# A change to a kernel

A Trainium2 kernel in raw Bass. Each change is traced through the code before it is run; then its result is given, and at the end why.

## The inputs

The reference program's inputs, by name, type and shape:

~~~text
x: float32 [6250, 256]
src: int32 [200000]
dst: int32 [200000]
edge_attr_64: float32 [200000, 64]
edge_weight: float32 [200000]
L0_gnn_weight: float32 [256, 256]
L0_gnn_attn_l: float32 [4, 64]
L0_gnn_attn_r: float32 [4, 64]
L1_gnn_ln_g: float32 [256]
L1_gnn_ln_b: float32 [256]
L1_gnn_Wq: float32 [256, 256]
L1_gnn_bq: float32 [256]
L1_gnn_Wk: float32 [256, 256]
L1_gnn_bk: float32 [256]
L1_gnn_Wv: float32 [256, 256]
L1_gnn_bv: float32 [256]
L1_gnn_Wo: float32 [256, 256]
L1_gnn_bo: float32 [256]
L1_gnn_Wdk: float32 [256, 64]
L1_gnn_bdk: float32 [256]
L1_gnn_Wdv: float32 [256, 64]
L1_gnn_bdv: float32 [256]
~~~

## The kernel

This version passes the check below. Parts that the changes do not touch are left out, as marked.

~~~python
import math
from contextlib import ExitStack
import concourse.bass as bass
from concourse import mybir
P = 128
F32 = mybir.dt.float32
F32R = mybir.dt.float32r
BF16 = mybir.dt.bfloat16
I32 = mybir.dt.int32
U32 = mybir.dt.uint32
ALU = mybir.AluOpType
ACT = mybir.ActivationFunctionType
AX = mybir.AxisListType
EPS = 1e-5
SLOPE = 0.01
CUTOFF = 5.0
H = 256
HEADS = 4
DH = H // HEADS
# ... lines 20 to 28 left out
             "tiles": (LOT, LOT), "tiles_before": (0, LOT)}
    def __init__(self, eng, name, kinds):
        self.eng, self.kinds = eng, kinds.split()
        self.now, self.next, self.after, self.now16, self.next16, self.tiles, self.tiles_before = (
            eng.alloc_register(f"{name}_{x}") if x in self.kinds else None
            for x in ("now", "next", "after", "now16", "next16", "tiles", "tiles_before"))
# ... lines 35 to 40 left out
                 "tiles": self.tiles, "tiles_before": self.tiles_before}
        return [(every[kind], kind) for kind in self.kinds]
    def tile(self, j):
        return self.eng.snap(self.tiles, min_val=LOT) + (j + 1)
# ... lines 45 to 55 left out
def gnn_kernel(nc, x, src_tiles, dst_tiles, edge_weight_tiles, src_first, dst_first, attr_groups, n_edges,
               weight, attn_l, attn_r, ln_g, ln_b, wqkv_t, bqkv, wo_t, bo, wd_t, bd, out):
    N = x.shape[0]
    BLOCKS = src_tiles.shape[1] // BLOCK_TILES
    TILES = -(-N // (P * LOT)) * LOT
    NP = TILES * P
    assert NP >= N + P, "a window that starts at the last node stays in the tables"
    LOTS = TILES // LOT
    FULL, REST = N // P, N % P
    TAB = H + 2 * HEADS
    MASKED = BLOCKS * BLOCK - n_edges
    xt_tab = nc.dram_tensor("xt_tab", (NP, TAB), F32, kind="Internal").ap()
    q_tab = nc.dram_tensor("q_tab", (NP, 2 * H), F32, kind="Internal").ap()
    kv_tab = nc.dram_tensor("kv_tab", (NP, 2 * H), F32, kind="Internal").ap()
    sum_tab = nc.dram_tensor("sum_tab", (NP, H), F32, kind="Internal").ap()
    with ExitStack() as top:
        def keep(name, shape, dt):
            return top.enter_context(nc.sbuf_tensor(name, shape, dt))
        x_sb = keep("x_sb", [P, TILES, H], F32)
# ... lines 75 to 79 left out
        bias_qkv = keep("bias_qkv", [P, 3 * H], F32)
# ... lines 81 to 84 left out
        first_idx = keep("first_idx", [P, 2, TILES], I32)
        window_f = keep("window_f", [P, BLOCKS], F32)
        walk = keep("walk", [P, 2, BLOCKS], I32)
        total = keep("total", [P, 1], I32)
        wd_hi_lo = keep("wd_hi_lo", [P, 2 * H], F32R)
        wd_bias = keep("wd_bias", [P, 2 * H], F32R)
        with nc.cleanup_on_exit(), ExitStack() as ctx:
            def sb(name, shape, dt):
                return ctx.enter_context(nc.sbuf_tensor(name, shape, dt))
            def psum(name, shape, dt):
                return ctx.enter_context(nc.psum_tensor(name, shape, dt))
            def sem(name):
                return nc.alloc_semaphore(name=name)
# ... lines 98 to 136 left out
            turned, turned_copied, projected, projected_copied, out_free = (
                sem(n) for n in ("turned", "turned_copied", "projected", "projected_copied", "out_free"))
            with nc.Block() as block:
                @block.sync
                def _(sp):
# ... lines 142 to 161 left out
                def _(pool):
# ... lines 163 to 189 left out
                    for j in range(LOT):
                        first = ((LOTS - 1) * LOT + j) * P
                        if first < N:
                            rows = min(P, N - first)
                            load(slice(first, first + rows), j, rows)
                @block.scalar
                def _(act):
# ... lines 197 to 203 left out
                    act.dma_start(first_idx[:, 1, :], dst_first).then_inc(small_landed, 16)
# ... lines 205 to 209 left out
                    act.dma_start(bd_raw[64:65, :], bd.unsqueeze(0)).then_inc(wd_landed, 16)
                    act.dma_start(bd_raw[96:97, :], bd.unsqueeze(0)).then_inc(wd_landed, 16)
                    act.dma_start(x_sb[:, 0:FULL, :], x[0:FULL * P, :].rearrange("(i p) c -> p i c", p=P)).then_inc(x_landed, 16)
                    act.wait_ge(pad_zero, 1)
                    act.dma_start(x_sb[0:REST, FULL, :], x[FULL * P:N, :]).then_inc(x_landed, 16)
                    turn = Turns(act, "act_project", "tiles tiles_before")
                    act.sem_inc(turned_copied, LOT)
                    nc.scalar.preload_act_table(ACT.Sin)
                    with act.Fori(0, LOTS):
                        for j in range(LOT):
                            act.wait_ge(turned, turn.tile(j))
                            wait_slot(act, projected, j, turn)
                            nc.scalar.copy(x_t[:, j % 2, :], turned_ps[:, j % 2, 0:H]).then_inc(turned_copied, 1)
                        turn.step()
                    act.wait_ge(wd_landed, 64)
                    nc.scalar.copy(wd_hi_lo[:], wd_raw[:]).then_inc(wd_rounded, 1)
                    nc.scalar.copy(wd_bias[0:R, :], wd_raw[0:R, :]).then_inc(wd_rounded, 1)
                    nc.scalar.copy(wd_bias[R:P, :], bd_raw[R:P, :]).then_inc(wd_rounded, 1)
                    act.wait_ge(angle_ready, 1)
                    nc.scalar.activation(phase[:], wrapped[:], ACT.Sin, bias=half_pi[:], scale=-math.pi / CUTOFF).then_inc(sine_ready, 1)
# ... lines 230 to 232 left out
                def _(pe):
                    pe.wait_ge(ident_ready, 2)
                    turn = Turns(pe, "pe_project", "now16 tiles tiles_before")
                    pe.sem_inc(turned, LOT)
                    pe.sem_inc(projected, LOT)
                    def turn_tile(j, lands):
                        if lands:
                            pe.wait_ge(landed[j], turn.now16)
                        wait_slot(pe, turned_copied, j, turn)
                        for k in range(2):
                            last = nc.tensor.transpose(turned_ps[:, j % 2, k * P:(k + 1) * P], x_in[:, j, k * P:(k + 1) * P], ident[:])
                        last.then_inc(turned, 1)
                    def lot_products(lands):
                        turn_tile(0, lands[0])
                        for j in range(LOT):
                            if j + 1 < LOT:
                                turn_tile(j + 1, lands[j + 1])
                            pe.wait_ge(turned_copied, turn.tile(j))
# ... lines 251 to 266 left out
                def _(dve):
# ... lines 268 to 285 left out
                    nc.vector.tensor_copy(b_wide[:], ln_cols[:, 1, :].unsqueeze(2).broadcast_to([P, 2, P])).then_inc(b_ready, 1)
# ... lines 287 to 289 left out
                    nc.vector.tensor_reduce(ends[:, 1, :], by_block, AX.X, ALU.max).then_inc(ends_ready, 1)
                    then(nc.vector.tensor_reduce(ends[:, 0, :], by_block, AX.X, ALU.min))
                    nc.vector.tensor_scalar(ends[:, 0, :], ends[:, 0, :], -1.0, None, ALU.mult).then_inc(ends_ready, 1)
# ... lines 293 to 305 left out
                    nc.vector.scalar_tensor_tensor(out=wrapped[:], in0=wrapped[:], scalar=-1.0, in1=wrapped[:], op0=ALU.mult, op1=ALU.max).then_inc(angle_ready, 1)
# ... lines 307 to 309 left out
                    for k in range(2):
                        nc.vector.tensor_scalar(wqkv[:, k, :], wqkv[:, k, :], ln_cols[:, 0, k:k + 1], None, ALU.mult)
                    dve.wait_ge(all_ready, 1)
                    nc.vector.tensor_scalar(window_f[:], all_ends[:, 0, :], -1.0, None, ALU.mult)
                    then(nc.vector.tensor_tensor(spread[:], all_ends[:, 1, :], all_ends[:, 0, :], ALU.add))
# ... lines 315 to 317 left out
                    nc.vector.tensor_scalar(walk[:, 0, :], spread_i[:], 1, None, ALU.add)
                    then(nc.vector.tensor_copy(spread[:], spread_i[:]))
                    then(nc.vector.tensor_reduce(further[:], spread[:], AX.X, ALU.add))
                    nc.vector.tensor_scalar(total[:], further[:], float(BLOCKS), None, ALU.add)
                    dve.wait_ge(iota_ready, 2)
                    nc.vector.tensor_copy(steps[:], steps_i[:])
                    nc.vector.tensor_copy(iota[:], iota_i[:].unsqueeze(2).broadcast_to([P, P, GROUP]))
                    turn = Turns(dve, "dve_project", "tiles tiles_before")
# ... lines 326 to 333 left out
                    nc.vector.tensor_tensor(wd_hi_lo[R:P, :], wd_raw[R:P, :], wd_hi_lo[R:P, :], ALU.subtract)
                    nc.vector.tensor_tensor(wd_bias[96:97, :], bd_raw[96:97, :], wd_bias[96:97, :], ALU.subtract)
                    dve.wait_ge(sine_ready, 1)
                    then(nc.vector.tensor_scalar(phase[:], phase[:], -0.5, 0.5, ALU.mult, ALU.add))
                    nc.vector.tensor_tensor(cut[:], cut[:], phase[:], ALU.mult)
        layer0(nc, dict(
            x_sb=x_sb, ident=ident, wqkv=wqkv, bias_qkv=bias_qkv, first_idx=first_idx,
            xt_tab=xt_tab, q_tab=q_tab, kv_tab=kv_tab, sum_tab=sum_tab, TILES=TILES, TAB=TAB))
        edge_stage(nc, dict(
            ident_bf=ident_bf, iota=iota, steps=steps, src_tiles=src_tiles, dst_f=dst_f, cut=cut, window_f=window_f, walk=walk, total=total,
            wd_hi_lo=wd_hi_lo, wd_bias=wd_bias, q_tab=q_tab, kv_tab=kv_tab, sum_tab=sum_tab, attr_groups=attr_groups,
            NP=NP, N=N, BLOCKS=BLOCKS))
        output_stage(nc, dict(
            x_sb=x_sb, ident=ident, wo=wo, bo_rep=bo_rep, sum_tab=sum_tab, out=out, TILES=TILES, LOTS=LOTS, N=N))
def wait_slot(eng, group, j, turn):
    if j >= 2:
        eng.wait_ge(group, turn.tile(j - 2))
    else:
        eng.wait_ge(group, turn.tile_before(LOT - 2 + j))
class Scope:
    def __init__(self, nc, ctx, prefix):
        self.nc, self.ctx, self.prefix = nc, ctx, prefix
    def sb(self, name, shape, dt):
        return self.ctx.enter_context(self.nc.sbuf_tensor(self.prefix + name, shape, dt))
    def psum(self, name, shape, dt):
        return self.ctx.enter_context(self.nc.psum_tensor(self.prefix + name, shape, dt))
    def sem(self, name):
        return self.nc.alloc_semaphore(name=self.prefix + name)
    def sems(self, name, n):
        return [self.sem(f"{name}{j}") for j in range(n)]
def layer0(nc, shared):
# ... lines 365 to 372 stand in the diff
    with nc.cleanup_on_exit(), ExitStack() as ctx:
        scope = Scope(nc, ctx, "l0_")
        sb, psum, sem, sems = scope.sb, scope.psum, scope.sem, scope.sems
        by_src = sb("by_src", [P, RING, TAB], F32)
        by_dst = sb("by_dst", [P, RING, TAB], F32)
        score = sb("score", [P, 2, C, HEADS], F32)
        leaky = sb("leaky", [P, 2, C, HEADS], F32)
        top_score = sb("top_score", [P, 2, C], F32)
        prob = sb("prob", [P, 2, C, HEADS], F32)
        total = sb("total", [P, 2, C], F32)
# ... lines 383 to 436 stand in the diff
                for k in range(TILES // LOT):
# ... lines 438 to 450 stand in the diff
                def turn_tile(t):
                    pe.wait_ge(normed_ready, t + 1)
                    if t >= 2:
                        pe.wait_ge(turned_copied, t - 1)
                    for k in range(2):
                        last = nc.tensor.transpose(turned_ps[:, t % 2, k * P:(k + 1) * P], normed[:, t % RING, k * P:(k + 1) * P], ident[:])
                    last.then_inc(turned, 1)
                turn_tile(0)
                turn_tile(1)
                pe.wait_ge(rows_ready, 1)
                for t in range(TILES):
                    if t + 2 < TILES:
# ... lines 463 to 477 stand in the diff
                    last.then_inc(kv_done, 1)
            @block.scalar
            def _(act):
                def copy_turned(t):
                    act.wait_ge(turned, t + 1)
                    if t >= SLOTS:
# ... lines 484 to 646 stand in the diff
                dve.wait_ge(rows_zero, 1)
# ... lines 648 to 678 stand in the diff
        self.eng, self.kinds = eng, kinds.split()
        self.cur, self.prev, self.prev2, self.now16, self.next16, self.now32, self.late32 = (
            eng.alloc_register(f"{name}_{x}") if x in self.kinds else None
            for x in ("cur", "prev", "prev2", "now16", "next16", "now32", "late32"))
        for register, kind in self.registers():
            eng.reg_mov(register, self.KINDS[kind][0])
    def registers(self):
        every = {"cur": self.cur, "prev": self.prev, "prev2": self.prev2, "now16": self.now16, "next16": self.next16,
                 "now32": self.now32, "late32": self.late32}
        return [(every[kind], kind) for kind in self.kinds]
    def of(self, c, lag):
        return self.cur if c >= lag else self.prev
    def of_last(self, c, lag):
        assert c >= lag
        return self.prev
    def before(self, c, lag):
        return self.prev if c >= lag else self.prev2
    def step(self):
        for register, kind in self.registers():
            self.eng.reg_add(register, register, self.KINDS[kind][1])
def edge_stage(nc, shared):
    ident_bf, iota, steps, src_tiles, dst_f, cut, window_f, walk, total, wd_hi_lo, wd_bias = (
        shared[n] for n in ("ident_bf", "iota", "steps", "src_tiles", "dst_f", "cut", "window_f", "walk", "total", "wd_hi_lo", "wd_bias"))
    q_tab, kv_tab, sum_tab, attr_groups, NP, N, BLOCKS = (
        shared[n] for n in ("q_tab", "kv_tab", "sum_tab", "attr_groups", "NP", "N", "BLOCKS"))
    G = GROUP
    GROUPS = BLOCK_TILES // G
    HALF = BLOCK_TILES // 2
    with nc.cleanup_on_exit(), ExitStack() as ctx:
        scope = Scope(nc, ctx, "e_")
        sb, psum, sem, sems = scope.sb, scope.psum, scope.sem, scope.sems
# ... lines 710 to 725 left out
        prior = sb("prior", [P, H], F32)
        gate_ps = psum("gate_ps", [P, G, 2 * H], F32)
        q_ps = psum("q_ps", [P, G, H], F32)
        hot_ps = psum("hot_ps", [P, 2 * G, P], BF16)
        sum_ps = psum("sum_ps", [P, 2 * H], F32)
        attr_landed, idx_landed, q_landed = sems("attr_landed", GROUPS), sems("idx_landed", 2), sem("q_landed")
        kv_landed = [sems(f"kv_landed{i}_", 2) for i in range(GROUPS)]
        stored, prior_landed, all_stored = sem("stored"), sem("prior_landed"), sem("all_stored")
        high_ready, low_ready, hot_ready, turned, hot_t_ready = (
            sems(n, GROUPS) for n in ("high_ready", "low_ready", "hot_ready", "turned", "hot_t_ready"))
        gate_done, silu_ready, q_done, gated_ready, dotted, weighed_ready = (
            [sems(f"{n}{i}_", 2) for i in range(GROUPS)]
            for n in ("gate_done", "silu_ready", "q_done", "gated_ready", "dotted", "weighed_ready"))
        silu_dot_ready, attn_ready, summed = (sems(n, GROUPS) for n in ("silu_dot_ready", "attn_ready", "summed"))
        place_ready, cut_ready, sums_ready = sem("place_ready"), sem("cut_ready"), sem("sums_ready")
        go, ones_step, pool_ready, dve_ready = sem("go"), sem("ones_step"), sem("pool_ready"), sem("dve_ready")
# ... lines 742 to 755 left out
        with nc.Block() as block:
            @block.sync
            def _(sp):
# ... lines 759 to 768 left out
                def load_idx(half, t):
                    sp.wait_ge(go, 1)
                    sp.wait_ge(gated_ready[2 * half + 1][1], visit.prev)
                    sp.dma_start(idx[:, half * HALF:(half + 1) * HALF],
                                 src_tiles[:, bass.ds(t * BLOCK_TILES + half * HALF, HALF)]).then_inc(idx_landed[half], 16)
                def rows_of(register):
                    row = nc.s_assert_within(sp.snap(register), 0, NP - P,
# ... lines 776 to 787 left out
                with sp.Fori(0, BLOCKS) as t:
                    n = visits(sp, t)
                    node = sp.value_load(walk[0:1, 1, bass.ds(t, 1)], min_val=0, max_val=N - 1)
                    with sp.Fori(0, n) as r:
# ... lines 792 to 797 left out
                        sp.wait_ge(q_done[GROUPS - 1][1], visit.prev)
                        sp.dma_start(q_win[:].bitcast(F32), q_tab[bass.ds(window_row(sp, node, r), P), :]).then_inc(q_landed, 16)
# ... lines 800 to 811 left out
            def _(pool):
                visit = Visits(pool, "pool_e", "now16")
                pool.sem_inc(go, 1)
                def gather(k):
                    pool.indirect_dma_start(kv[:, k, :], None, kv_tab,
                                            bass.IndirectOffsetOnAxis(ap=idx[:, k:k + 1], axis=0)).then_inc(kv_landed[k // G][k % G // 2], 16)
# ... lines 818 to 836 left out
            def _(pe):
# ... lines 838 to 901 left out
            def _(act):
# ... lines 903 to 921 left out
                def weigh(c):
                    s = slot(c, 3)
                    act.wait_ge(attn_ready[s], visit.of(c, 3))
                    if c == 0:
                        act.wait_ge(summed[GROUPS - 1], visit.prev2)
                    else:
                        act.wait_ge(summed[c - 1], visit.prev)
                    for k in range(G):
                        last = nc.scalar.activation(weighed_hot[:, s % 2, k, :], hot[:, s, :, k], ACT.Copy, scale=attn[:, s * G + k:s * G + k + 1])
                        if k % 2:
                            last.then_inc(weighed_ready[s][k // 2], 1)
# ... lines 933 to 954 left out
            def _(dve):
# ... lines 956 to 978 left out
                def dot_rows(c, p):
# ... lines 980 to 983 left out
                    for k in (2 * p, 2 * p + 1):
                        rows = gated[:, s * G + k, 0:H]
# ... lines 986 to 1045 left out
def output_stage(nc, shared):
    x_sb, ident, wo, bo_rep, sum_tab, out, TILES, LOTS, N = (
        shared[n] for n in ("x_sb", "ident", "wo", "bo_rep", "sum_tab", "out", "TILES", "LOTS", "N"))
    with nc.cleanup_on_exit(), ExitStack() as ctx:
        scope = Scope(nc, ctx, "o_")
        sb, psum, sem, sems = scope.sb, scope.psum, scope.sem, scope.sems
        sums = sb("sums", [P, LOT, H], F32)
        sums_t = sb("sums_t", [P, 2, 2 * P], F32)
        summed = sb("summed", [P, LOT, H], F32)
        stats = sb("stats", [P, LOT, 6], F32)
        mean_var = sb("mean_var", [P, LOT, 2], F32)
        padded_var = sb("padded_var", [P, LOT], F32)
        inverse = sb("inverse", [P, LOT], F32)
        rstd = sb("rstd", [P, LOT], F32)
        shift = sb("shift", [P, LOT], F32)
# ... lines 1061 to 1064 left out
        turned, turned_copied, done, biased, sum_ready, stat_ready, result_ready, result_free = (
            sem(n) for n in ("turned", "turned_copied", "done", "biased", "sum_ready", "stat_ready", "result_ready", "result_free"))
        var_ready, padded, inverse_ready, rstd_ready, shift_ready = (
            sem(n) for n in ("var_ready", "padded", "inverse_ready", "rstd_ready", "shift_ready"))
        with nc.Block() as block:
            @block.sync
            def _(sp):
# ... lines 1072 to 1080 left out
            def _(pool):
# ... lines 1082 to 1100 left out
                for j in range(LOT):
                    first = ((LOTS - 1) * LOT + j) * P
                    if first < N:
                        rows = min(P, N - first)
# ... lines 1105 to 1109 left out
            def _(pe):
# ... lines 1111 to 1132 left out
            def _(act):
# ... lines 1134 to 1142 left out
                def root():
                    act.wait_ge(inverse_ready, turn.next)
                    nc.scalar.activation(rstd[:], inverse[:], ACT.Sqrt).then_inc(rstd_ready, 1)
                def norm(j):
                    act.wait_ge(shift_ready, turn.now)
                    act.wait_ge(result_free, turn.tile_before(j))
                    nc.scalar.activation(result[:, j, :], summed[:, j, :], ACT.Identity, bias=shift[:, j:j + 1],
                                         scale=rstd[:, j:j + 1]).then_inc(result_ready, 1)
# ... lines 1151 to 1208 left out
    tiles = -(-n_nodes // (P * LOT)) * LOT
# ... lines 1210 to 1212 left out
        last = values[n_edges - BLOCK:].reshape(1, BLOCK_TILES, P)
# ... lines 1214 to 1217 left out
        last = values[n_edges - BLOCK:].reshape(-1, SPAN, R)
# ... lines 1219 to 1243 left out
~~~

## The check

Each version is built for the chip and then run in the instruction-level simulator with its race detector on. The run must end, and the outputs must be finite and agree with the reference within bounds. A version can fail by a data race, a semaphore race, a deadlock, NaN or inf, wrong values, a read of memory that it has not written, or a refusal by the build. The simulator fills memory that was never written with NaN and refuses most reads of bytes that still belong to an earlier tile.

## Change 1, to the kernel above

~~~diff
--- before.py
+++ after.py
@@ -365,8 +365,14 @@
     x_sb, ident, wqkv, bias_qkv, first_idx = (shared[n] for n in ("x_sb", "ident", "wqkv", "bias_qkv", "first_idx"))
     xt_tab, q_tab, kv_tab, sum_tab, TILES, TAB = (shared[n] for n in ("xt_tab", "q_tab", "kv_tab", "sum_tab", "TILES", "TAB"))
     C = 5
-    CHUNKS = TILES // C
+    SIZES = (2, 3) + (C,) * (TILES // C - 1)
+    CHUNKS = len(SIZES)
+    STARTS = [sum(SIZES[:g]) for g in range(CHUNKS)]
+    assert sum(SIZES) == TILES
+    CHUNK_OF = [g for g in range(CHUNKS) for _ in range(SIZES[g])]
+    LANDED = [16 * sum(SIZES[g % 3:g + 1:3]) for g in range(CHUNKS)]
     RING = 2 * C
+    OUT = 6
     SLOTS = 3
     LOW_ROW = 32
     BIAS_ROWS = 64
@@ -383,54 +389,70 @@
         inverted_total = sb("inverted_total", [P, 2, C], F32)
         alpha = sb("alpha", [P, 2, C, HEADS], F32)
         weighed = sb("weighed", [P, 3, H], F32)
+        halved = sb("halved", [P, 3, 2 * DH], F32)
         mixed = sb("mixed", [P, 3, DH], F32)
         summed = sb("summed", [P, RING, H], F32)
-        stats = sb("stats", [P, 2, RING, 6], F32)
-        mean_var = sb("mean_var", [P, 2, 2, C, 2], F32)
-        padded_var = sb("padded_var", [P, 2, 2, C], F32)
+        stats = sb("stats", [P, RING, 6], F32)
+        mean_var = sb("mean_var", [P, 2, C, 2], F32)
+        padded_var = sb("padded_var", [P, 2, C], F32)
+        unit_var = sb("unit_var", [P, 2, C], F32)
+        padded_unit = sb("padded_unit", [P, 2, C], F32)
+        unit_inverse = sb("unit_inverse", [P, 2, C], F32)
         inverse = sb("inverse", [P, 2, 2, C], F32)
         rstd = sb("rstd", [P, 2, 2, C], F32)
         shift = sb("shift", [P, 2, 2, C], F32)
         normed = sb("normed", [P, RING, H], F32)
         normed_t = sb("normed_t", [P, SLOTS, 2 * P], F32)
-        q_out = sb("q_out", [P, RING, 2 * H], F32R)
-        kv_out = sb("kv_out", [P, RING, 2 * H], F32)
-        bias_rows = sb("bias_rows", [BIAS_ROWS, 3 * H], F32R)
+        q_full = sb("q_full", [P, OUT, H], F32)
+        q_out = sb("q_out", [P, OUT, 2 * H], F32R)
+        kv_out = sb("kv_out", [P, OUT, 2 * H], F32)
+        bias_rows = sb("bias_rows", [BIAS_ROWS, 2 * H], F32R)
         ones_rows = sb("ones_rows", [BIAS_ROWS, P], F32R)
         zeros = sb("zeros", [P, H], F32)
         turned_ps = psum("turned_ps", [P, 2, 512], F32)
         q_ps = psum("q_ps", [P, SLOTS, 512], F32)
         kv_ps = psum("kv_ps", [P, SLOTS, 2 * H], F32)
-        src_landed, dst_landed = sems("src_landed", 2), sems("dst_landed", 2)
+        src_landed, dst_landed = sems("src_landed", 3), sems("dst_landed", 3)
         scored, leaked, topped, centred, exped, totalled, inverted, alpha_ready = (
             sem(n) for n in ("scored", "leaked", "topped", "centred", "exped", "totalled", "inverted", "alpha_ready"))
-        weighed_ready, mixed_ready, sum_ready, x1_ready, normed_ready = (
-            sem(n) for n in ("weighed", "mixed", "sum", "x1", "normed_ready"))
-        stat_ready, var_ready, padded, inverse_ready, rstd_ready, shift_ready = (
-            sems(n, 2) for n in ("stat", "var_ready", "padded", "inverse_ready", "rstd_ready", "shift_ready"))
-        turned, turned_copied, q_done, kv_done, q_high, q_low, kv_copied = (
-            sem(n) for n in ("turned", "turned_copied", "q_done", "kv_done", "q_high", "q_low", "kv_copied"))
-        q_stored, kv_stored = sems("q_stored", RING), sems("kv_stored", RING)
+        weighed_ready, halved_ready, mixed_ready, sum_ready, x1_ready, normed_ready = (
+            sem(n) for n in ("weighed", "halved", "mixed", "sum", "x1", "normed_ready"))
+        stat_ready, var_ready, padded, first_inverse, unit_ready, unit_padded, unit_inverted, inverse_ready, rstd_ready, shift_ready = (
+            sem(n) for n in ("stat", "var_ready", "padded", "first_inverse", "unit_ready", "unit_padded", "unit_inverted", "inverse_ready",
+                             "rstd_ready", "shift_ready"))
+        turned, turned_copied, q_done, q_biased, kv_done, q_high, q_low, kv_copied = (
+            sem(n) for n in ("turned", "turned_copied", "q_done", "q_biased", "kv_done", "q_high", "q_low", "kv_copied"))
+        q_stored, kv_stored = sems("q_stored", OUT), sems("kv_stored", OUT)
         zero_ready, sums_zeroed, rows_zero, rows_high, rows_ready = (
             sem(n) for n in ("zero_ready", "sums_zeroed", "rows_zero", "rows_high", "rows_ready"))
         def chunk(g):
-            return range(g * C, (g + 1) * C)
+            return range(STARTS[g], STARTS[g] + SIZES[g]) if 0 <= g < CHUNKS else range(0)
         def rows(t):
             return slice(t * P, (t + 1) * P)
         with nc.Block() as block:
             @block.gpsimd
             def _(pool):
+                def first_norm(g):
+                    pool.wait_ge(shift_ready, g + 1)
+                    for i, t in enumerate(chunk(g)):
+                        nc.gpsimd.tensor_scalar(x_sb[:, t, :], summed[:, t % RING, :], rstd[:, g % 2, 0, i:i + 1], shift[:, g % 2, 0, i:i + 1],
+                                                ALU.mult, ALU.add).then_inc(x1_ready, 1)
                 for g in range(CHUNKS):
-                    if g >= 2:
-                        pool.wait_ge(scored, g - 1)
+                    last = chunk(g)[-1]
+                    if last >= RING:
+                        pool.wait_ge(scored, CHUNK_OF[last - RING] + 1)
                     for t in chunk(g):
                         pool.indirect_dma_start(by_src[:, t % RING, :], None, xt_tab,
-                                                bass.IndirectOffsetOnAxis(ap=first_idx[:, 0, t:t + 1], axis=0)).then_inc(src_landed[g % 2], 16)
+                                                bass.IndirectOffsetOnAxis(ap=first_idx[:, 0, t:t + 1], axis=0)).then_inc(src_landed[g % 3], 16)
                     for t in chunk(g):
                         if t >= RING:
                             pool.wait_ge(weighed_ready, t - RING + 1)
                         pool.indirect_dma_start(by_dst[:, t % RING, :], None, xt_tab,
-                                                bass.IndirectOffsetOnAxis(ap=first_idx[:, 1, t:t + 1], axis=0)).then_inc(dst_landed[g % 2], 16)
+                                                bass.IndirectOffsetOnAxis(ap=first_idx[:, 1, t:t + 1], axis=0)).then_inc(dst_landed[g % 3], 16)
+                    if g >= 2:
+                        first_norm(g - 2)
+                first_norm(CHUNKS - 2)
+                first_norm(CHUNKS - 1)
             @block.sync
             def _(sp):
                 sp.wait_ge(zero_ready, 1)
@@ -438,13 +460,13 @@
                     sp.dma_start(sum_tab[k * LOT * P:(k + 1) * LOT * P, :].rearrange("(i p) c -> p i c", p=P),
                                  zeros[:].unsqueeze(1).broadcast_to([P, LOT, H])).then_inc(sums_zeroed, 16)
                 for t in range(TILES):
+                    sp.wait_ge(kv_copied, t + 1)
+                    sp.dma_start(kv_tab[rows(t), :], kv_out[:, t % OUT, :]).then_inc(kv_stored[t % OUT], 16)
                     sp.wait_ge(q_low, t + 1)
-                    sp.dma_start(q_tab[rows(t), :], q_out[:, t % RING, :].bitcast(F32)).then_inc(q_stored[t % RING], 16)
-                    sp.wait_ge(kv_copied, t + 1)
-                    sp.dma_start(kv_tab[rows(t), :], kv_out[:, t % RING, :]).then_inc(kv_stored[t % RING], 16)
-                for s in range(RING):
-                    sp.wait_ge(q_stored[s], 16 * (TILES // RING))
-                    sp.wait_ge(kv_stored[s], 16 * (TILES // RING))
+                    sp.dma_start(q_tab[rows(t), :], q_out[:, t % OUT, :].bitcast(F32)).then_inc(q_stored[t % OUT], 16)
+                for s in range(OUT):
+                    sp.wait_ge(q_stored[s], 16 * len(range(s, TILES, OUT)))
+                    sp.wait_ge(kv_stored[s], 16 * len(range(s, TILES, OUT)))
                 sp.wait_ge(sums_zeroed, 16 * (TILES // LOT))
             @block.tensor
             def _(pe):
@@ -463,15 +485,14 @@
                         turn_tile(t + 2)
                     pe.wait_ge(turned_copied, t + 1)
                     if t >= SLOTS:
-                        pe.wait_ge(q_low, t - SLOTS + 1)
-                    nc.tensor.matmul(q_ps[:, t % SLOTS, 0:H], ones_rows[:], bias_rows[:, 0:H], start=True, stop=False)
+                        pe.wait_ge(q_biased, t - SLOTS + 1)
                     for k in range(2):
                         last = nc.tensor.matmul(q_ps[:, t % SLOTS, 0:H], normed_t[:, t % SLOTS, k * P:(k + 1) * P], wqkv[:, k, 0:H],
-                                                start=False, stop=(k == 1))
+                                                start=(k == 0), stop=(k == 1))
                     last.then_inc(q_done, 1)
                     if t >= SLOTS:
                         pe.wait_ge(kv_copied, t - SLOTS + 1)
-                    nc.tensor.matmul(kv_ps[:, t % SLOTS, :], ones_rows[:], bias_rows[:, H:3 * H], start=True, stop=False)
+                    nc.tensor.matmul(kv_ps[:, t % SLOTS, :], ones_rows[:], bias_rows[:], start=True, stop=False)
                     for k in range(2):
                         last = nc.tensor.matmul(kv_ps[:, t % SLOTS, :], normed_t[:, t % SLOTS, k * P:(k + 1) * P], wqkv[:, k, H:3 * H],
                                                 start=False, stop=(k == 1))
@@ -484,163 +505,165 @@
                         act.wait_ge(kv_done, t - SLOTS + 1)
                     nc.scalar.copy(normed_t[:, t % SLOTS, :], turned_ps[:, t % 2, 0:H]).then_inc(turned_copied, 1)
                 def round_q(t):
-                    act.wait_ge(q_done, t + 1)
-                    if t >= RING:
-                        act.wait_ge(q_stored[t % RING], 16 * (t // RING))
-                    nc.scalar.copy(q_out[:, t % RING, 0:H], q_ps[:, t % SLOTS, 0:H]).then_inc(q_high, 1)
+                    act.wait_ge(q_biased, t + 1)
+                    if t >= OUT:
+                        act.wait_ge(q_stored[t % OUT], 16 * (t // OUT))
+                    nc.scalar.copy(q_out[:, t % OUT, 0:H], q_full[:, t % OUT, :]).then_inc(q_high, 1)
                 def copy_kv(t):
                     act.wait_ge(kv_done, t + 1)
-                    if t >= RING:
-                        act.wait_ge(kv_stored[t % RING], 16 * (t // RING))
-                    nc.scalar.copy(kv_out[:, t % RING, :], kv_ps[:, t % SLOTS, :]).then_inc(kv_copied, 1)
+                    if t >= OUT:
+                        act.wait_ge(kv_stored[t % OUT], 16 * (t // OUT))
+                    nc.scalar.copy(kv_out[:, t % OUT, :], kv_ps[:, t % SLOTS, :]).then_inc(kv_copied, 1)
                 def evacuate(t):
                     if 0 <= t < TILES:
                         copy_turned(t)
                     if 0 <= t - 2 < TILES:
-                        round_q(t - 2)
                         copy_kv(t - 2)
+                    if 0 <= t - 3 < TILES:
+                        round_q(t - 3)
                 def probabilities(g):
                     act.wait_ge(centred, g + 1)
                     if g >= 2:
                         act.wait_ge(alpha_ready, g - 1)
-                    nc.scalar.activation(prob[:, g % 2, :, :], score[:, g % 2, :, :], ACT.Exp).then_inc(exped, 1)
-                def root(norm, g):
-                    act.wait_ge(inverse_ready[norm], g + 1)
-                    nc.scalar.activation(rstd[:, norm, g % 2, :], inverse[:, norm, g % 2, :], ACT.Sqrt).then_inc(rstd_ready[norm], 1)
-                def first_norm(g, i):
-                    t = g * C + i
+                    nc.scalar.activation(prob[:, g % 2, 0:SIZES[g], :], score[:, g % 2, 0:SIZES[g], :], ACT.Exp).then_inc(exped, 1)
+                def root(g):
+                    act.wait_ge(inverse_ready, g + 1)
+                    nc.scalar.activation(rstd[:, g % 2, :, 0:SIZES[g]], inverse[:, g % 2, :, 0:SIZES[g]], ACT.Sqrt).then_inc(rstd_ready, 1)
+                def second_norm(g, i):
+                    t = STARTS[g] + i
                     if i == 0:
-                        act.wait_ge(shift_ready[0], g + 1)
-                    nc.scalar.activation(x_sb[:, t, :], summed[:, t % RING, :], ACT.Identity,
-                                         bias=shift[:, 0, g % 2, i:i + 1], scale=rstd[:, 0, g % 2, i:i + 1]).then_inc(x1_ready, 1)
-                def second_norm(g, i):
-                    t = g * C + i
-                    if i == 0:
-                        act.wait_ge(shift_ready[1], g + 1)
+                        act.wait_ge(shift_ready, g + 1)
                     if t >= RING:
                         act.wait_ge(turned, t - RING + 1)
-                    nc.scalar.activation(normed[:, t % RING, :], x_sb[:, t, :], ACT.Identity,
-                                         bias=shift[:, 1, g % 2, i:i + 1], scale=rstd[:, 1, g % 2, i:i + 1]).then_inc(normed_ready, 1)
+                    nc.scalar.activation(normed[:, t % RING, :], summed[:, t % RING, :], ACT.Identity,
+                                         bias=shift[:, g % 2, 1, i:i + 1], scale=rstd[:, g % 2, 1, i:i + 1]).then_inc(normed_ready, 1)
                 act.wait_ge(rows_zero, 1)
                 for row in (0, LOW_ROW):
-                    last = nc.scalar.copy(bias_rows[row:row + 1, :], bias_qkv[row:row + 1, :])
+                    last = nc.scalar.copy(bias_rows[row:row + 1, :], bias_qkv[row:row + 1, H:3 * H])
                 last.then_inc(rows_high, 1)
-                for g in range(CHUNKS + 2):
-                    first = (g - 2) * C
+                for g in range(CHUNKS + 1):
+                    leaving = list(chunk(g - 1))
+                    for t in leaving[0:1]:
+                        evacuate(t)
                     if g < CHUNKS:
                         probabilities(g)
-                    evacuate(first)
-                    if 0 <= g - 1 < CHUNKS:
-                        root(1, g - 1)
-                        for i in range(C):
-                            second_norm(g - 1, i)
-                            if i == 2:
-                                evacuate(first + 1)
+                    for t in leaving[1:3]:
+                        evacuate(t)
+                    if g < CHUNKS:
+                        root(g)
+                        for i in range(SIZES[g]):
+                            second_norm(g, i)
+                            if i % 2:
+                                for t in leaving[3 + i // 2:4 + i // 2]:
+                                    evacuate(t)
                     else:
-                        evacuate(first + 1)
-                    evacuate(first + 2)
-                    evacuate(first + 3)
-                    if g < CHUNKS:
-                        root(0, g)
-                        for i in range(C):
-                            first_norm(g, i)
-                            if i == 2:
-                                evacuate(first + 4)
-                    else:
-                        evacuate(first + 4)
-                evacuate(TILES)
-                evacuate(TILES + 1)
+                        for t in leaving[3:]:
+                            evacuate(t)
+                for t in range(TILES, TILES + 3):
+                    evacuate(t)
             @block.vector
             def _(dve):
+                def add_bias(t):
+                    if 0 <= t < TILES:
+                        dve.wait_ge(q_done, t + 1)
+                        if t >= OUT:
+                            dve.wait_ge(q_low, t - OUT + 1)
+                        nc.vector.tensor_tensor(q_full[:, t % OUT, :], q_ps[:, t % SLOTS, 0:H], bias_qkv[:, 0:H], ALU.add).then_inc(q_biased, 1)
                 def low_q(t):
                     if 0 <= t < TILES:
                         dve.wait_ge(q_high, t + 1)
-                        nc.vector.tensor_tensor(q_out[:, t % RING, H:2 * H], q_ps[:, t % SLOTS, 0:H], q_out[:, t % RING, 0:H], ALU.subtract).then_inc(q_low, 1)
+                        nc.vector.tensor_tensor(q_out[:, t % OUT, H:2 * H], q_full[:, t % OUT, :], q_out[:, t % OUT, 0:H], ALU.subtract).then_inc(q_low, 1)
+                def queries(tiles):
+                    for t in tiles:
+                        add_bias(t - 2)
+                        low_q(t - 4)
                 def scores(g):
-                    s = g % 2
-                    dve.wait_ge(src_landed[s], 16 * C * (g // 2 + 1))
-                    dve.wait_ge(dst_landed[s], 16 * C * (g // 2 + 1))
-                    ring = slice(s * C, (s + 1) * C)
+                    s, n = g % 2, SIZES[g]
+                    dve.wait_ge(src_landed[g % 3], LANDED[g])
+                    dve.wait_ge(dst_landed[g % 3], LANDED[g])
+                    first = STARTS[g] % RING
+                    ring = slice(first, first + n)
                     if g >= 2:
                         dve.wait_ge(exped, g - 1)
-                    nc.vector.tensor_tensor(score[:, s, :, :], by_src[:, ring, H:H + HEADS], by_dst[:, ring, H + HEADS:], ALU.add).then_inc(scored, 1)
+                    nc.vector.tensor_tensor(score[:, s, 0:n, :], by_src[:, ring, H:H + HEADS], by_dst[:, ring, H + HEADS:], ALU.add).then_inc(scored, 1)
                     dve.wait_ge(scored, g + 1)
-                    nc.vector.scalar_tensor_tensor(out=leaky[:, s, :, :], in0=score[:, s, :, :], scalar=SLOPE, in1=score[:, s, :, :],
+                    nc.vector.scalar_tensor_tensor(out=leaky[:, s, 0:n, :], in0=score[:, s, 0:n, :], scalar=SLOPE, in1=score[:, s, 0:n, :],
                                                    op0=ALU.mult, op1=ALU.max).then_inc(leaked, 1)
                 def centre(g):
-                    s = g % 2
+                    s, n = g % 2, SIZES[g]
                     dve.wait_ge(leaked, g + 1)
-                    nc.vector.tensor_reduce(top_score[:, s, :], leaky[:, s, :, :], AX.X, ALU.max).then_inc(topped, 1)
+                    nc.vector.tensor_reduce(top_score[:, s, 0:n], leaky[:, s, 0:n, :], AX.X, ALU.max).then_inc(topped, 1)
                     dve.wait_ge(topped, g + 1)
-                    nc.vector.tensor_tensor(score[:, s, :, :], leaky[:, s, :, :], top_score[:, s, :].unsqueeze(2).broadcast_to([P, C, HEADS]),
+                    nc.vector.tensor_tensor(score[:, s, 0:n, :], leaky[:, s, 0:n, :], top_score[:, s, 0:n].unsqueeze(2).broadcast_to([P, n, HEADS]),
                                             ALU.subtract).then_inc(centred, 1)
                 def alphas(g):
-                    s = g % 2
+                    s, n = g % 2, SIZES[g]
                     dve.wait_ge(exped, g + 1)
-                    nc.vector.tensor_reduce(total[:, s, :], prob[:, s, :, :], AX.X, ALU.add).then_inc(totalled, 1)
+                    nc.vector.tensor_reduce(total[:, s, 0:n], prob[:, s, 0:n, :], AX.X, ALU.add).then_inc(totalled, 1)
                     dve.wait_ge(totalled, g + 1)
-                    nc.vector.reciprocal(inverted_total[:, s, :], total[:, s, :]).then_inc(inverted, 1)
+                    nc.vector.reciprocal(inverted_total[:, s, 0:n], total[:, s, 0:n]).then_inc(inverted, 1)
                     dve.wait_ge(inverted, g + 1)
-                    nc.vector.tensor_tensor(alpha[:, s, :, :], prob[:, s, :, :], inverted_total[:, s, :].unsqueeze(2).broadcast_to([P, C, HEADS]),
+                    nc.vector.tensor_tensor(alpha[:, s, 0:n, :], prob[:, s, 0:n, :], inverted_total[:, s, 0:n].unsqueeze(2).broadcast_to([P, n, HEADS]),
                                             ALU.mult).then_inc(alpha_ready, 1)
-                def weigh(g, i):
-                    t = g * C + i
-                    if i == 0:
-                        dve.wait_ge(alpha_ready, g + 1)
-                    nc.vector.tensor_tensor(weighed[:, t % 3, :].rearrange("p (h d) -> p h d", h=HEADS),
-                                            by_dst[:, t % RING, 0:H].rearrange("p (h d) -> p h d", h=HEADS),
-                                            alpha[:, g % 2, i, :].unsqueeze(2).broadcast_to([P, HEADS, DH]), ALU.mult).then_inc(weighed_ready, 1)
                 def mix(g, meanwhile):
-                    for i in range(C + 4):
-                        if i < C:
-                            weigh(g, i)
-                        if 0 <= i - 1 < C:
-                            t = g * C + i - 1
+                    n = SIZES[g]
+                    for i in range(n + 5):
+                        if i < n:
+                            t = STARTS[g] + i
+                            if i == 0:
+                                dve.wait_ge(alpha_ready, g + 1)
+                            nc.vector.tensor_tensor(weighed[:, t % 3, :].rearrange("p (h d) -> p h d", h=HEADS),
+                                                    by_dst[:, t % RING, 0:H].rearrange("p (h d) -> p h d", h=HEADS),
+                                                    alpha[:, g % 2, i, :].unsqueeze(2).broadcast_to([P, HEADS, DH]), ALU.mult).then_inc(weighed_ready, 1)
+                        if 0 <= i - 1 < n:
+                            t = STARTS[g] + i - 1
                             dve.wait_ge(weighed_ready, t + 1)
-                            nc.vector.tensor_reduce(mixed[:, t % 3, :], weighed[:, t % 3, :].rearrange("p (h d) -> p d h", h=HEADS), AX.X, ALU.add).then_inc(mixed_ready, 1)
-                        if 0 <= i - 2 < C:
-                            t = g * C + i - 2
+                            nc.vector.tensor_tensor(halved[:, t % 3, :], weighed[:, t % 3, 0:2 * DH], weighed[:, t % 3, 2 * DH:], ALU.add).then_inc(halved_ready, 1)
+                        if 0 <= i - 2 < n:
+                            t = STARTS[g] + i - 2
+                            dve.wait_ge(halved_ready, t + 1)
+                            nc.vector.tensor_tensor(mixed[:, t % 3, :], halved[:, t % 3, 0:DH], halved[:, t % 3, DH:], ALU.add).then_inc(mixed_ready, 1)
+                        if 0 <= i - 3 < n:
+                            t = STARTS[g] + i - 3
                             dve.wait_ge(mixed_ready, t + 1)
                             if t >= RING:
                                 dve.wait_ge(x1_ready, t - RING + 1)
+                                dve.wait_ge(normed_ready, t - RING + 1)
                             nc.vector.tensor_tensor(summed[:, t % RING, :].rearrange("p (h d) -> p h d", h=HEADS),
                                                     x_sb[:, t, :].rearrange("p (h d) -> p h d", h=HEADS),
                                                     mixed[:, t % 3, :].unsqueeze(1).broadcast_to([P, HEADS, DH]), ALU.add).then_inc(sum_ready, 1)
-                        if 0 <= i - 3 < C:
-                            t = g * C + i - 3
+                        if 0 <= i - 4 < n:
+                            t = STARTS[g] + i - 4
                             dve.wait_ge(sum_ready, t + 1)
-                            nc.vector.bn_stats(stats[:, 0, t % RING, :], summed[:, t % RING, :]).then_inc(stat_ready[0], 1)
-                        if 0 <= i - 4 < C:
-                            gather_stats(0, g, i - 4)
-                        if i in meanwhile:
-                            low_q(meanwhile[i])
-                def gather_stats(norm, g, i):
-                    t = g * C + i
-                    dve.wait_ge(stat_ready[norm], t + 1)
-                    last = nc.vector.bn_aggr(mean_var[:, norm, g % 2, i, :], stats[:, norm, t % RING, :])
-                    if i == C - 1:
-                        last.then_inc(var_ready[norm], 1)
-                def invert(norm, g):
-                    s = g % 2
-                    dve.wait_ge(var_ready[norm], g + 1)
-                    nc.vector.tensor_scalar(padded_var[:, norm, s, :], mean_var[:, norm, s, :, 1], EPS, None, ALU.add).then_inc(padded[norm], 1)
-                    dve.wait_ge(padded[norm], g + 1)
+                            nc.vector.bn_stats(stats[:, t % RING, :], summed[:, t % RING, :]).then_inc(stat_ready, 1)
+                        if 0 <= i - 5 < n:
+                            t = STARTS[g] + i - 5
+                            dve.wait_ge(stat_ready, t + 1)
+                            last = nc.vector.bn_aggr(mean_var[:, g % 2, i - 5, :], stats[:, t % RING, :])
+                        if i in (2, 5):
+                            queries(meanwhile[i // 3:i // 3 + 1])
+                    last.then_inc(var_ready, 1)
+                def invert(g):
+                    s, n = g % 2, SIZES[g]
+                    dve.wait_ge(var_ready, g + 1)
+                    nc.vector.tensor_scalar(padded_var[:, s, 0:n], mean_var[:, s, 0:n, 1], EPS, None, ALU.add).then_inc(padded, 1)
+                    dve.wait_ge(padded, g + 1)
                     if g >= 2:
-                        dve.wait_ge(rstd_ready[norm], g - 1)
-                    nc.vector.reciprocal(inverse[:, norm, s, :], padded_var[:, norm, s, :]).then_inc(inverse_ready[norm], 1)
-                def shifts(norm, g):
-                    s = g % 2
-                    dve.wait_ge(rstd_ready[norm], g + 1)
-                    nc.vector.scalar_tensor_tensor(out=shift[:, norm, s, :], in0=mean_var[:, norm, s, :, 0], scalar=-1.0, in1=rstd[:, norm, s, :],
-                                                   op0=ALU.mult, op1=ALU.mult).then_inc(shift_ready[norm], 1)
-                def second_stats(g):
-                    for i in range(C + 1):
-                        if i < C:
-                            t = g * C + i
-                            dve.wait_ge(x1_ready, t + 1)
-                            nc.vector.bn_stats(stats[:, 1, t % RING, :], x_sb[:, t, :]).then_inc(stat_ready[1], 1)
-                        if i >= 1:
-                            gather_stats(1, g, i - 1)
+                        dve.wait_ge(rstd_ready, g - 1)
+                    nc.vector.reciprocal(inverse[:, s, 0, 0:n], padded_var[:, s, 0:n]).then_inc(first_inverse, 1)
+                    dve.wait_ge(first_inverse, g + 1)
+                    nc.vector.tensor_tensor(unit_var[:, s, 0:n], mean_var[:, s, 0:n, 1], inverse[:, s, 0, 0:n], ALU.mult).then_inc(unit_ready, 1)
+                    dve.wait_ge(unit_ready, g + 1)
+                    nc.vector.tensor_scalar(padded_unit[:, s, 0:n], unit_var[:, s, 0:n], EPS, None, ALU.add).then_inc(unit_padded, 1)
+                    dve.wait_ge(unit_padded, g + 1)
+                    nc.vector.reciprocal(unit_inverse[:, s, 0:n], padded_unit[:, s, 0:n]).then_inc(unit_inverted, 1)
+                    dve.wait_ge(unit_inverted, g + 1)
+                    nc.vector.tensor_tensor(inverse[:, s, 1, 0:n], inverse[:, s, 0, 0:n], unit_inverse[:, s, 0:n], ALU.mult).then_inc(inverse_ready, 1)
+                def shifts(g):
+                    s, n = g % 2, SIZES[g]
+                    dve.wait_ge(rstd_ready, g + 1)
+                    nc.vector.scalar_tensor_tensor(out=shift[:, s, :, 0:n], in0=mean_var[:, s, 0:n, 0].unsqueeze(1).broadcast_to([P, 2, n]), scalar=-1.0,
+                                                   in1=rstd[:, s, :, 0:n], op0=ALU.mult, op1=ALU.mult).then_inc(shift_ready, 1)
                 nc.vector.memset(zeros[:], 0.0).then_inc(zero_ready, 1)
                 nc.vector.memset(bias_rows[:].bitcast(F32), 0.0)
                 nc.vector.memset(ones_rows[:].bitcast(F32), 0.0).then_inc(rows_zero, 1)
@@ -648,31 +671,28 @@
                 for row in (0, LOW_ROW):
                     nc.vector.memset(ones_rows[row:row + 1, :].bitcast(F32), 1.0)
                 dve.wait_ge(rows_high, 1)
-                nc.vector.tensor_tensor(bias_rows[LOW_ROW:LOW_ROW + 1, :], bias_qkv[LOW_ROW:LOW_ROW + 1, :], bias_rows[LOW_ROW:LOW_ROW + 1, :],
+                nc.vector.tensor_tensor(bias_rows[LOW_ROW:LOW_ROW + 1, :], bias_qkv[LOW_ROW:LOW_ROW + 1, H:3 * H], bias_rows[LOW_ROW:LOW_ROW + 1, :],
                                         ALU.subtract).then_inc(rows_ready, 1)
-                for g in range(CHUNKS + 2):
-                    first = (g - 2) * C
+                late = []
+                for g in range(CHUNKS + 1):
+                    leaving = list(chunk(g - 1))
                     if g < CHUNKS:
                         scores(g)
                         centre(g)
-                    low_q(first - 3)
-                    if 0 <= g - 1 < CHUNKS:
-                        second_stats(g - 1)
-                        invert(1, g - 1)
-                    low_q(first - 2)
+                    queries(late)
+                    late = leaving[4:]
                     if g < CHUNKS:
                         alphas(g)
-                    if 0 <= g - 1 < CHUNKS:
-                        shifts(1, g - 1)
+                    queries(leaving[0:1])
                     if g < CHUNKS:
-                        mix(g, {2: first - 1, 5: first, 7: first + 1})
-                        invert(0, g)
-                        shifts(0, g)
+                        mix(g, leaving[1:3])
+                        invert(g)
+                        shifts(g)
                     else:
-                        for t in (first - 1, first, first + 1):
-                            low_q(t)
-                for t in range(TILES - 3, TILES):
-                    low_q(t)
+                        queries(leaving[1:3])
+                    queries(leaving[3:4])
+                queries(late)
+                queries(range(TILES, TILES + 4))
 class Visits:
     KINDS = {"cur": (3, 1), "prev": (2, 1), "prev2": (1, 1), "now16": (16, 16), "next16": (32, 16), "now32": (32, 32), "late32": (16, 32)}
     def __init__(self, eng, name, kinds):
~~~

### Trace

1. The hunks in order.
 - Setup: chunk sizes become (2, 3, 5, 5, ...), with `STARTS`, `CHUNK_OF`, `LANDED` and `OUT = 6`.
 - Buffers: `halved`, `unit_*` and `q_full` are new. `stats`, `mean_var`, `padded_var` lose an index. `rstd`, `shift`, `inverse` are now indexed [chunk parity, norm, i]. `q_out`, `kv_out` have 6 slots and `bias_rows` is 2H wide. Gathers use three semaphores each.
 - Pool: runs `first_norm`, two chunks behind the gathers.
 - SP: stores kv before q, over 6 slots.
 - PE: the q bias matmul goes, and `q_ps` reuse waits on `q_biased`.
 - Act: one `root` per chunk; `second_norm` reads `summed`; `round_q` reads `q_full`.
 - DVE: `add_bias`, pairwise head sums, a combined variance chain, one `shifts` per chunk.

2. Chunks. STARTS = 0, 2, 5, 10, 15, and the sizes sum to TILES. Ring slots are 0-1, 2-4, 5-9, 0-4, 5-9, so no slice wraps. LANDED is 32, 48, 80, then 16·(2+5) = 112 for g=3 and 16·(3+5) = 128 for g=4. Could a later gather fill an earlier count? Gather 3 waits `scored` ≥ CHUNK_OF[4]+1 = 2 and gather 4 waits 3. Both follow the landing waits of the chunk that last used the same semaphore, so the counts stay unambiguous.

3. Gather slots. `by_src` reuse waits on `scored` of the chunk that holds last-RING. `by_dst` reuse waits `weighed_ready` ≥ t-9, the last reader of slot t-10. Tile 10 waits 1 and tile 19 waits 10, and both readers precede.

4. PE banks. `q_ps`, `kv_ps` and `turned_ps` take 3+3+2 banks of 2 KiB. PE at t ≥ 3 waits `q_biased` ≥ t-2, so tile t-3 has left its q slot, and `kv_copied` guards the kv slot. The q group now opens with `start=(k == 0)`, which the Trainium skill's PSUM page calls the required first matmul of a group. kv keeps its bias matmul at `start=True`. Operands match: [64, P] against [64, 2H].

5. q path. `add_bias(t)` waits `q_low` ≥ t-5 before reusing `q_full[t % 6]`, and `low_q` there follows `q_high`, so both readers of tile t-6 are done. `round_q` waits for the store of t-6, and `low_q` waits for `q_high`. The bias is now read on all 128 partitions of `bias_qkv`. Its filling is not printed, but `b_wide` is broadcast to P columns and the tensor is declared [P, 3H]. Nothing printed shows missing rows.

6. Does the pipeline stall at the start? With two tiles normed, PE turns 0 and 1 and then needs `normed_ready` 3 from chunk 1. Act iteration 1 only copies turned tiles 0 and 1, then norms 2, 3, 4. Iteration 2 evacuates 2 (`kv_done` 1 is reachable), then 3 with `round_q(0)`, which needs DVE's `queries([2])`. That query follows `alphas(2)`, whose exponential precedes evacuate(3). evacuate(4) needs `q_biased` 2, given at mix step i=2. Step i=5 runs `low_q(0)`, whose `q_high` comes from evacuate(3). No cycle.

7. A middle trip, g=4. evacuate(10) needs `q_biased` 8 from `queries([9])`, the late query before `alphas(4)`; its `low_q(5)` was fed by evacuate(8). It also needs `kv_done` 9: PE t=8 needs `q_biased` 6 and `kv_copied` 6, both met. copy_kv(8) needs tile 2 stored, which SP reaches after q_low of tile 1, from iteration 3. At the tail, queries up to T+3 reach `low_q(T-1)` and evacuate(T+2) reaches `round_q(T-1)`. SP's final count `16 * len(range(s, TILES, OUT))` matches the uneven slots. This runs to its end.

8. The arithmetic of the second norm. x1 has mean 0 and variance v·inv, so the combined scale is sqrt(inv · 1/(v·inv + EPS)) and the shift is -mean times it. The code forms exactly that. The head sum 256→128→64 adds all four heads.

9. `summed` slots. `mix` waits both `x1_ready` and `normed_ready` ≥ t-9 when `t >= RING`, covering the Pool and Act readers. `x_sb[t]` is rewritten by Pool only after `shift_ready`, downstream of DVE's read.

10. `rstd` and `shift` have two chunk slots, and Pool is a new reader: `rstd[:, g % 2, 0, i:i + 1], shift[:, g % 2, 0, i:i + 1]`. What holds `root(g)` until Pool has finished `first_norm(g-2)`? `root` waits only `act.wait_ge(inverse_ready, g + 1)`. DVE waits on `x1_ready` only inside `mix`, under `if t >= RING:`.
 - g=4: tile 19 waits `x1_ready` ≥ 10, all of chunk 2. Ordered.
 - g=3: tile 14 waits 5, all of chunk 1. Ordered.
 - g=2: tiles 5 to 9 are below RING = 10, so there is no wait on `x1_ready` at all.

11. Following g=2. Pool issues gathers 2, then `first_norm(0)`, waiting only `shift_ready` ≥ 1 and reading `rstd[:, 0, 0, 0:2]` and `shift[:, 0, 0, 0:2]`. DVE's `scores(2)` waits on gather DMAs issued before that Pool work, so their landing says nothing about it. DVE then runs mix(2) and invert(2). Act's `root(2)` writes `rstd[:, 0, :, 0:5]`, and `shifts(2)` writes `shift[:, 0, :, 0:5]`. `rstd_ready`, `normed_ready` and `q_biased` carry no Pool event. The first later Pool events, gather 3 landings, are awaited in `scores(3)`, after both writes. The overlapping bytes are columns 0 and 1 of norm 0 in slot 0, with no semaphore path. The architecture page states that engines run in parallel and synchronise only through semaphores.

12. Remaining slots. `inverse` waits `rstd_ready` ≥ g-1. `prob` waits `alpha_ready`. `weighed`, `halved` and `mixed` are DVE-only, with a semaphore waited before each read. Pool's tensor_scalar touches SBUF only, so its operands are legal.

13. The waits appear acyclic, the values finite and correct. The short first chunks leave chunk 2 without the `x1_ready` wait that later chunks get, so Pool's read of chunk 0's scale and shift is unordered with their overwrite by Act and DVE. In likely timing Pool finishes earlier, but an ordering-based detector should report the pair. The forecast is a data race on `rstd`, then `shift`.

Verdict before the run: it fails with a data race (chance of passing: 17 in 100).

### Result

The version failed with a data race.

~~~text
RaceCondition: Single-core race (core 0)
WRITE(l0_rstd) without proper synchronization with prior op READ(l0_rstd) which is Pool instruction #85, but this WRITE is only synchronized with Pool instructions through #63.
Prior Instruction I-1224 :  PL TensorScalarPtr wait:S[l0_shift_ready]>=1 out=[dt.float32@x_sb_set:[[12800, 128], [1, 256]]] in=[dt.float32@l0_summed_set:[[2560, 128], [1, 256]], dt.float32@l0_rstd_set:[[20, 128], [1, 1]], dt.float32@l0_shift_set:[[20, 128], [1, 1]]] op0=AluOpType.mult reverse0=False op1=AluOpType.add reverse1=False apply_transpose=False is_tensor_scalar_addr=False is_scalar_tensor_tensor=False is_tensor_tensor_scan=False negate_second_output=False  update:S[l0_x1]++1
Current Instruction I-2434 : ACT Activation wait:S[l0_inverse_ready]>=3 out=[dt.float32@l0_rstd_set:[[20, 128], [1, 10]]] in=[dt.float32@l0_inverse_set:[[20, 128], [1, 10]], 0, 1, 0] func=ActivationFunctionType.Sqrt  update:S[l0_rstd_ready]++1
~~~

## Trying a fix

Steps 10 and 11 found this fault. Pool #85, I-1224 with `wait:S[l0_shift_ready]>=1`, is `first_norm(0)` reading `l0_rstd`; ACT I-2434, waiting `l0_inverse_ready` >= 3, is `root(2)` overwriting it. Its synchronization reaches only Pool #63. `shifts(2)` endangers `shift` likewise.

~~~diff
--- before.py
+++ after.py
@@ -529,4 +529,6 @@
                 def root(g):
                     act.wait_ge(inverse_ready, g + 1)
+                    if g >= 2:
+                        act.wait_ge(x1_ready, STARTS[g - 1])
                     nc.scalar.activation(rstd[:, g % 2, :, 0:SIZES[g]], inverse[:, g % 2, :, 0:SIZES[g]], ACT.Sqrt).then_inc(rstd_ready, 1)
                 def second_norm(g, i):
~~~

`STARTS[g - 1]` counts every tile through chunk g-2, so `root(g)` follows Pool's reads. `shifts(g)` waits for `rstd_ready` from that root, which orders the `shift` overwrite too. Pool reaches `first_norm(g - 2)` after gathers g, which need only `scored` and `weighed_ready` from mixes already issued before `invert(g)`, so no cycle appears. One producer raises `x1_ready`, in order. The remaining risk is a second race hidden by the first, or unprinted `bias_qkv` filling. Chance of passing: 86 in 100.

The patched version passed the check.

The run confirms the cure: the `x1_ready` wait in `root` orders Pool's reads before the overwrite. The patched version was not run on a chip. It adds no unneeded order, since from chunk 3 on `mix` has already waited for the same counts. It gives up only the overlap of `root(2)` with `first_norm(0)`. No run tested `shift` alone, and the printed code shows no other place to mend.

## Why change 1 failed

A slot of `rstd` or `shift` may be rewritten only after every reader of it has finished, and the change made Pool a reader. The rule follows from the code.

Before the change Act wrote `rstd` and itself ran the norms that read it. DVE's own reads of `rstd`, in `shifts`, came before the `inverse_ready` that the next `root` on that slot awaits, and its `second_stats` waited `x1_ready` before the first norm's `shift` was reused.

A chip could be harmed: the architecture page says engines run in parallel and synchronise only through semaphores, so a late Pool would scale chunk 0 with chunk 2's values. That is not run.

The trace in hindsight. The forecast was right; steps 10 and 11 decided it, and they hold.

Step 5 rested on the left-out filling of `bias_qkv`. The patched version still reads all its rows in `add_bias`, which settles that doubt in the simulator. Its pass likewise supports the no-cycle argument of steps 6 and 7, whose waits it keeps beside the added one.

The `shift` overlap that step 11 adds is sound by the code, but no run shows it: the message stops at `rstd`, and the one added wait closes both. Step 13's "likely timing" is a guess.

To carry over. When a read moves to another engine, look for an order from that reader's finish to each rewrite of the bytes it reads, by a direct wait or through a chain of semaphores. Check the first reuse separately where the only such wait is guarded by another ring's length and the first chunks are shorter.
